# A change to a kernel

A Trainium2 kernel in Tile for eight cores. Each change is traced through the code before it is run; then its result is given, and at the end why.

## The inputs

From the reference program:

~~~python
kernel_name = 'mk_prb_d1_jaxref_r4_1b7da6'
~~~

The reference program's inputs, by name, type and shape, before any split over the cores:

~~~text
L0_attn_hidden_states: bfloat16 [1, 2048, 1024]
L0_attn_in_proj_w: bfloat16 [10304, 1024]
L0_attn_conv_weight: bfloat16 [6144, 4]
L0_attn_conv_bias: bfloat16 [6144]
L0_attn_dt_bias: bfloat16 [64]
L0_attn_A_log: bfloat16 [64]
L0_attn_D: bfloat16 [64]
L0_attn_norm_weight: bfloat16 [4096]
L0_attn_out_proj_w: bfloat16 [1024, 4096]
L0_ffn_W_base: bfloat16 [1024, 1024]
L0_ffn_b_base: bfloat16 [1024]
L0_ffn_W_router: bfloat16 [8, 1024]
L0_ffn_A: bfloat16 [8, 16, 1024]
L0_ffn_B: bfloat16 [8, 1024, 16]
~~~

## The kernel

This version passes the check below.

~~~python
import concourse.bass as bass
import concourse.tile as tile
from concourse import mybir
from concourse.masks import make_identity
BF = mybir.dt.bfloat16
F32 = mybir.dt.float32
ALU = mybir.AluOpType
ACT = mybir.ActivationFunctionType
ALL = ("core_a", "core_b", "hbm")
RG = [list(range(8))]
L = 2048
DM = 1024
W = 512
NW = L // W
T = W // 8
Q = 128
NQ = W // Q
KT = DM // 128
NT = 6
EPS = 1e-5
PIECES = [(0, 0, 4), (1, 0, 4), (2, 0, 4), (3, 0, 2), (3, 2, 1), (3, 3, 1)]
LOADS = {0: [4], 1: [5], 2: [6, 7], 3: [8], 5: [9], 6: [10, 11], 7: [12, 13], 9: [14], 10: [15]}
EARLY = {6: [10], 8: [12], 10: [15]}
DIFF_AT = {0: [4], 1: [5], 2: [6], 3: [7], 4: [8], 5: [9], 7: [11], 8: [13], 9: [14]}
EXP_AT = {0: [2], 1: [3, 4], 2: [5], 4: [6], 5: [7, 8], 6: [9, 10], 8: [11], 9: [12, 13], 10: [14, 15]}
NSEM = NW + 2 + 2 * len(PIECES)
EXPS, SILU = "natural_log_exp_and_others", "silu_and_others"
def input_shard_spec():
    return {
        "L0_attn_A_log": (ALL,),
        "L0_attn_D": (ALL,),
        "L0_attn_norm_weight": (ALL,),
        "L0_attn_out_proj_w": (None, ALL),
        "L0_ffn_W_base": (ALL, None),
        "L0_ffn_b_base": (ALL,),
        "L0_ffn_B": (None, ALL, None),
    }
def kernel(tc, ins, outs):
    nc = tc.nc
    V, S, P, PE, SP = nc.vector, nc.scalar, nc.gpsimd, nc.tensor, nc.sync
    hs = ins["L0_attn_hidden_states"]
    in_w = ins["L0_attn_in_proj_w"]
    cw, cb = ins["L0_attn_conv_weight"], ins["L0_attn_conv_bias"]
    out = outs[0]
    pid = SP.partition_id()
    from contextlib import ExitStack
    with ExitStack() as es:
        const = es.enter_context(tc.sbuf_pool(name="const", bufs=1))
        keep = es.enter_context(tc.sbuf_pool(name="keep", bufs=1))
        xn = [keep.tile([128, 8, KT, T], BF, name=f"xn{w}") for w in range(NW)]
        recv = [keep.tile([128, 8, NQ, 128], BF, name=f"recv{w}") for w in range(2)]
        g0 = keep.tile([128, 8, KT, T], BF, name="g0")
        hwt_all = keep.tile([128, 8, NW, T], BF, name="hwt_all")
        rdt = keep.tile([128, 8, 2, 8], F32, name="rdt")
        wo = keep.tile([128, 4, DM], BF, name="wo")
        wbt = keep.tile([128, KT + 1, 128], BF, name="wbt")
        resb = keep.tile([128, NW * NQ, 128], BF, name="resb")
        ps = es.enter_context(tc.psum_pool(name="ps", bufs=1))
        def bank(name, tag, dtype=F32, shape=None, bufs=1):
            return ps.tile(shape or [128, 512], dtype, name=name, tag=tag, bufs=bufs)
        ident = const.tile([128, 128], BF, name="ident")
        make_identity(nc, ident[:])
        identf = const.tile([128, 128], F32, name="identf")
        make_identity(nc, identf[:])
        one = const.tile([128, 1], BF, name="one")
        P.memset(one[:], 1.0)
        carry = const.tile([128, NT, 3], BF, name="carry")
        P.memset(carry[:], 0.0)
        onet = const.tile([128, 1], F32, name="onet")
        V.memset(onet[:], 1.0)
        mhalf = const.tile([128, 1], F32, name="mhalf")
        V.memset(mhalf[:], -0.5)
        ET = mybir.EngineType
        es.enter_context(tc.manual_schedule(engines={ET.Activation, ET.Pool, ET.SP}))
        wa = es.enter_context(tc.sbuf_pool(name="wa", bufs=2))
        cc = es.enter_context(tc.collective(
            replica_groups=RG, sems=NSEM,
            shared_outs=[t[:] for t in (*xn, *recv, g0, hwt_all, rdt)]))
        free_sems = list(cc.sems)
        def exchange(out, in_, **pattern):
            sem = free_sems.pop(0)
            inc = cc.remote_dma_broadcast_einops(out, in_, remote_sem=sem, **pattern)
            cc.wait_inc(sem, inc, acquire=[out])
        sstack = ExitStack()
        st = sstack.enter_context(tc.sbuf_pool(name="st", bufs=1))
        ident2 = st.tile([128, 2, 2, 128], F32, name="ident2")
        tri2 = st.tile([128, 2, 2, 128], F32, name="tri2")
        def build(t, sgns):
            P.memset(t[:], 0.0)
            for b in range(2):
                P.memset(t[64 * b:64 * b + 64, b], 1.0)
                for r in range(2):
                    blk = t[64 * b:64 * b + 64, b, r, :]
                    for sgn in sgns:
                        P.affine_select(out=blk, in_=blk, compare_op=ALU.is_ge, fill=0.0,
                                        base=-sgn * 64 * r, pattern=[[sgn, 128]], channel_multiplier=-sgn)
        build(tri2, (1,))
        xr = []
        for q in range(2):
            t = st.tile([128, DM], BF, name=f"xr{q}")
            SP.dma_start(out=t[:],
                         in_=hs[0].rearrange("(w r) c -> w r c", r=W)[2 * q:2 * q + 2, bass.ds(pid * T, T), :])
            xr.append(t)
        dtr_raw = st.tile([72, DM], BF, name="dtr_raw")
        S.dma_start(out=dtr_raw[0:64, :], in_=in_w[10240:10304, :])
        S.dma_start(out=dtr_raw[64:72, :], in_=ins["L0_ffn_W_router"][:, :])
        dtb = const.tile([128, 64], BF, name="dtb")
        S.dma_start(out=dtb[:], in_=ins["L0_attn_dt_bias"][:].partition_broadcast(128))
        alog = const.tile([128, 8], BF, name="alog")
        S.dma_start(out=alog[:], in_=ins["L0_attn_A_log"][:].partition_broadcast(128))
        a_raw = st.tile([128, DM], BF, name="a_raw")
        S.dma_start(out=a_raw[:], in_=ins["L0_ffn_A"][:, :, :].rearrange("e r d -> (e r) d"))
        raw = {}
        def load_rows(c, base):
            t = st.tile([128, DM], BF, name=f"raw{c}", tag="raw", bufs=6)
            SP.dma_start(out=t[:], in_=in_w[bass.ds(base, 128), :])
            raw[c] = t
        row_base = {c: pid * 512 + (4096 + c * 128) for c in range(4)}
        row_base[4] = pid * 128 + 8192
        row_base[5] = pid * 128 + 9216
        for c in range(4):
            row_base[6 + c] = pid * 512 + c * 128
        order = (4, 5, 0, 1, 2, 3)
        for c in order:
            load_rows(c, row_base[c])
        cwb = const.tile([128, NT, 4], BF, name="cwb")
        cbb = const.tile([128, NT], BF, name="cbb")
        SP.dma_start(out=cwb[:, 0:4, :], in_=cw[bass.ds(pid * 512, 512), :].rearrange("(a p) k -> p a k", p=128))
        SP.dma_start(out=cwb[:, 4, :], in_=cw[bass.ds(pid * 128 + 4096, 128), :])
        SP.dma_start(out=cwb[:, 5, :], in_=cw[bass.ds(pid * 128 + 5120, 128), :])
        SP.dma_start(out=cbb[:, 0:4], in_=cb[bass.ds(pid * 512, 512)].rearrange("(a p) -> p a", p=128))
        SP.dma_start(out=cbb[:, 4:5], in_=cb[bass.ds(pid * 128 + 4096, 128)].rearrange("(a p) -> p a", p=128))
        SP.dma_start(out=cbb[:, 5:6], in_=cb[bass.ds(pid * 128 + 5120, 128)].rearrange("(a p) -> p a", p=128))
        nwb = const.tile([128, 4], BF, name="nwb")
        SP.dma_start(out=nwb[:], in_=ins["L0_attn_norm_weight"][:].rearrange("(a p) -> p a", p=128))
        dsb = const.tile([128, 4], BF, name="dsb")
        for h in range(2):
            SP.dma_start(out=dsb[64 * h:64 * h + 64, :],
                         in_=ins["L0_attn_D"][:].rearrange("(j two) -> two j", two=2)[h, :].partition_broadcast(64))
        for c in (6, 7, 8, 9):
            load_rows(c, row_base[c])
        wo_raw = st.tile([128, KT, 512], BF, name="wo_raw")
        for h in range(2):
            SP.dma_start(out=wo_raw[:, 4 * h:4 * h + 4, :],
                         in_=ins["L0_attn_out_proj_w"][512 * h:512 * h + 512, :].rearrange("(a p) i -> p a i", p=128))
        wb_raw = st.tile([128, DM], BF, name="wb_raw", tag="raw", bufs=6)
        SP.dma_start(out=wb_raw[:], in_=ins["L0_ffn_W_base"][:, :])
        bm_raw = st.tile([128, 8, 16], BF, name="bm_raw")
        SP.dma_start(out=bm_raw[:], in_=ins["L0_ffn_B"][:, :, :].rearrange("e o r -> o e r"))
        bias = const.tile([128, 128], BF, name="bias")
        SP.dma_start(out=bias[:], in_=ins["L0_ffn_b_base"][:].partition_broadcast(128))
        startup = es.enter_context(ExitStack())
        startup.enter_context(tc.manual_schedule(engines={ET.PE, ET.DVE}))
        S.preload_act_table_set(EXPS)
        def evac(dst, src, on_act):
            if on_act:
                S.activation(dst, src, ACT.Copy)
            else:
                V.tensor_copy(out=dst, in_=src)
        def transpose_rows(src_of, n, name, tag):
            tp = bank(name, tag, BF, [128, KT, 128], bufs=2 if tag in ("acc", "out") else 1)
            for k in range(KT):
                PE.transpose(tp[:, k, :n], src_of(k), ident[:n, :n])
            return tp
        win = {}
        def make_win(c, tag, on_act):
            tp = transpose_rows(lambda k: raw[c][:, 128 * k:128 * k + 128], 128, "tpw", tag)
            win[c] = keep.tile([128, KT, 128], BF, name=f"win{c}")
            evac(win[c][:], tp[:], on_act)
        def norm_stats(q, halves):
            if 0 in halves:
                norm[q] = [st.tile([128, 2, 6], F32, name="stats", bufs=2)]
            stats = norm[q][0]
            for j in halves:
                V.bn_stats(stats[:, j, :], xr[q][:, 512 * j:512 * j + 512])
            if 1 in halves:
                mv = st.tile([128, 2], F32, name="mv", bufs=2)
                V.bn_aggr(mv[:], stats[:].rearrange("p a b -> p (a b)"))
                rs = st.tile([128, 1], F32, name="rs", bufs=2)
                V.tensor_scalar(out=rs[:], in0=mv[:, 1:2], scalar1=EPS, scalar2=None, op0=ALU.add)
                P.tensor_tensor(out=rs[:], in0=rs[:], in1=mhalf[:], op=ALU.pow)
                norm[q] += [mv, rs]
        def norm_apply(q, tag):
            _, mv, rs = norm[q]
            xq = xr[q]
            V.tensor_scalar(out=xq[:], in0=xq[:], scalar1=mv[:, 0:1], scalar2=rs[:], op0=ALU.subtract, op1=ALU.mult)
            tp = bank("tpx", tag, BF, [128, KT, 2, T])
            for k in range(KT):
                PE.transpose(tp[:, k, :, :].rearrange("p a b -> p (a b)"), xq[:, 128 * k:128 * k + 128], ident[:])
            return tp
        def norm_out(q, tp):
            m = mine[q] = st.tile([128, 2, KT, T], BF, name=f"mine{q}")
            V.tensor_copy(out=m[:, 0], in_=tp[:, :, 0, :])
            S.activation(m[:, 1], tp[:, :, 1, :], ACT.Copy)
        def gather_xn(w):
            exchange(xn[w][:], mine[w // 2][:, w % 2], repeat="R p k f -> S p R k f")
        def project_mine(q):
            hp = bank("hp", "out", F32, [128, 200], bufs=2)
            for k in range(KT):
                for j in range(2):
                    PE.matmul(hp[64 * j:64 * j + 64, :], mine[q][:, j, k, :], art[:, k, :],
                              start=(k == 0), stop=(k == KT - 1))
            return hp
        def step_sizes(q):
            z = st.tile([128, 64], F32, name="z", bufs=2)
            V.tensor_tensor(out=z[:], in0=hps[q][:, 128:192], in1=dtbf[:], op=ALU.add)
            e = st.tile([128, 64], F32, name="ze", bufs=2)
            V.tensor_scalar(out=e[:], in0=z[:], scalar1=-1.0, scalar2=None, op0=ALU.mult)
            V.tensor_tensor(out=e[:], in0=e[:], in1=z[:], op=ALU.min)
            S.activation(e[:], e[:], ACT.Exp)
            S.activation(e[:], e[:], ACT.Ln, bias=onet[:])
            return z, e
        def step_out(q, z, e):
            V.scalar_tensor_tensor(out=sdt[:, :, q, :], in0=z[:].rearrange("p (s h) -> p s h", s=8), scalar=0.0,
                                   in1=e[:].rearrange("p (s h) -> p s h", s=8), op0=ALU.max, op1=ALU.add)
        def router_exp(q):
            hp = hps[q]
            lg = st.tile([128, 8], F32, name="lg", bufs=2)
            V.tensor_copy(out=lg[:], in_=hp[:, 192:200])
            m8 = st.tile([128, 8], F32, name="m8", bufs=2)
            V.max(out=m8[:], in_=lg[:])
            nm = st.tile([128, 1], F32, name="nm", bufs=2)
            V.tensor_scalar(out=nm[:], in0=m8[:, 0:1], scalar1=-1.0, scalar2=None, op0=ALU.mult)
            ex = st.tile([128, 9], F32, name="ex", bufs=2)
            S.activation(ex[:, 0:8], lg[:], ACT.Exp, bias=nm[:])
            S.activation(ex[:, 8:9], m8[:, 1:2], ACT.Exp, bias=nm[:])
            return lg, m8, ex
        def router_weights(q, lg, m8, ex):
            den = st.tile([128, 1], F32, name="den", bufs=2)
            V.tensor_scalar(out=den[:], in0=ex[:, 8:9], scalar1=1.0, scalar2=0.5, op0=ALU.add, op1=ALU.mult)
            V.reciprocal(den[:], den[:])
            wt = st.tile([128, 8], F32, name="wt", bufs=2)
            V.scalar_tensor_tensor(out=wt[:], in0=lg[:], scalar=m8[:, 1:2], in1=ex[:, 0:8], op0=ALU.is_ge, op1=ALU.mult)
            V.tensor_scalar(out=wt[:], in0=wt[:], scalar1=den[:], scalar2=None, op0=ALU.mult)
            hw = st.tile([128, 8, 16], BF, name="hw", bufs=2)
            V.tensor_tensor(out=hw[:], in0=hps[q][:, 0:128].rearrange("p (e r) -> p e r", e=8),
                            in1=wt[:].unsqueeze(2).to_broadcast([128, 8, 16]), op=ALU.mult)
            return hw
        def router_out(q, hw):
            tp = bank("tph", "tr", BF, [128, 128])
            PE.transpose(tp[:], hw[:].rearrange("p e r -> p (e r)"), ident[:])
            V.tensor_copy(out=hwt[:, 2 * q:2 * q + 2, :].rearrange("p a b -> p (a b)"), in_=tp[:])
        def whole(src, mat, name):
            pt = bank(name, "misc", F32, [128, 2, NQ, 16])
            view = src[:].rearrange("p (j r) q h -> p r j (q h)", r=2)
            for b in range(2):
                for r in range(2):
                    PE.matmul(pt[:, b], mat[:, b, r, :], view[:, r], start=(r == 0), stop=(r == 1))
            return pt
        def heads(t, w, j):
            return t[:, w % 2, j, 8 * (w // 2):8 * (w // 2) + 8]
        art = st.tile([128, KT, 200], BF, name="art")
        sdt = st.tile([128, 8, 2, 8], F32, name="sdt")
        hwt = st.tile([128, NW, T], BF, name="hwt")
        da = const.tile([128, 8, 2, 8], F32, name="da")
        dtc = const.tile([128, 2, NQ, 16], F32, name="dtc")
        cum = const.tile([128, 2, NQ, 16], F32, name="cum")
        cts = st.tile([128, 128], F32, name="cts")
        dram = es.enter_context(tc.tile_pool(name="dram", bufs=1, space=bass.MemoryType.DRAM))
        dr = dram.tile([128, 128], F32, name="dr")
        norm, mine, hps = {}, {}, {}
        conv_out, gates = {}, {}
        cums, es_eb, es_E, es_end = {}, {}, {}, {}
        chunks = [(w, j) for w in range(NW) for j in range(NQ)]
        def proj(w, c):
            acc = bank("acc", "acc", bufs=2)
            for k in range(KT):
                PE.matmul(acc[:], win[c][:, k, :], xn[w][:, :, k, :], start=(k == 0), stop=(k == KT - 1))
            return acc
        def unit(w, c):
            conv(w, c, *conv_in(w, c, proj(w, c)))
        def conv_in(w, c, acc):
            if w not in conv_out:
                conv_out[w] = wa.tile([128, NT, W], BF, name="cv")
            h = wa.tile([128, 3 + W], BF, name="h")
            S.activation(h[:, 3:], acc[:], ACT.Copy)
            pr = wa.tile([128, 4, W], BF, name="pr")
            S.activation(pr[:, 3, :], acc[:], ACT.Identity, scale=cwf[:, c, 3:4])
            if w == 0:
                S.activation(pr[:, 2, 1:W], acc[:, 0:W - 1], ACT.Identity, scale=cwf[:, c, 2:3])
                P.memset(pr[:, 2, 0:1], 0.0)
                P.memset(h[:, 0:3], 0.0)
                P.tensor_copy(out=carry[:, c, :], in_=h[:, W:W + 3])
            return h, pr
        def conv(w, c, h, pr):
            if w:
                V.tensor_copy(out=h[:, 0:3], in_=carry[:, c, :])
                if w + 1 < NW:
                    V.tensor_copy(out=carry[:, c, :], in_=h[:, W:W + 3])
            for k in range(3 if w else 2):
                V.tensor_scalar(out=pr[:, k, :], in0=h[:, k:k + W], scalar1=cwf[:, c, k:k + 1], scalar2=None,
                                op0=ALU.mult)
            V.tensor_tensor(out=pr[:, 0:2, :], in0=pr[:, 0:2, :], in1=pr[:, 2:4, :], op=ALU.add)
            V.tensor_tensor(out=conv_out[w][:, c, :], in0=pr[:, 0, :], in1=pr[:, 1, :], op=ALU.add)
        def silu(w, c):
            t = conv_out[w]
            S.activation(t[:, c, :], t[:, c, :], ACT.Silu, bias=cbf[:, c:c + 1])
        def gate(w, c):
            if w not in gates:
                gates[w] = wa.tile([128, 4, W], BF, name="sg")
            acc = proj(w, 6 + c)
            S.activation(gates[w][:, c, :], acc[:], ACT.Silu)
        def decay_load(n):
            if n >= len(chunks):
                return
            w, j = chunks[n]
            row = (w % 2) * 64 + j * 16 + (w // 2) * 8
            cumb = wa.tile([128, 8, Q], F32, name="cumb", bufs=3)
            SP.dma_start(out=cumb[:], in_=dr[row:row + 8, :].partition_broadcast(128))
            cums[n] = [cumb, None]
        def decay_diff(n):
            if n >= len(chunks):
                return
            cumb = cums[n][0]
            cumd = cums[n][1] = wa.tile([128, 8, Q], F32, name="cumd", bufs=2)
            P.tensor_tensor(out=cumd[:], in0=cumb[:],
                            in1=heads(cum, *chunks[n]).unsqueeze(2).to_broadcast([128, 8, Q]), op=ALU.subtract)
            P.affine_select(out=cumd[:], in_=cumd[:], compare_op=ALU.is_ge, fill=-1.0e30, base=0,
                            pattern=[[0, 8], [1, Q]], channel_multiplier=-1)
        def decay_exp(n):
            if n >= len(chunks):
                return
            cumb, cumd = cums.pop(n)
            pool, bufs = (wa, 2) if n % 6 < 2 else (wb2, 4)
            eb = pool.tile([128, 8, Q], BF, name="eb", bufs=bufs)
            S.activation(eb[:], cumb[:], ACT.Exp)
            E = pool.tile([128, 8, Q], BF, name="E", bufs=bufs)
            S.activation(E[:], cumd[:], ACT.Exp)
            es_eb[chunks[n]], es_E[chunks[n]] = eb, E
            if n > 1:
                chunk_ends(*chunks[n])
        def chunk_ends(w, j):
            ends = es_end[w, j] = wa.tile([128, 2, 8], BF, name="ends", bufs=6)
            V.tensor_copy(out=ends[:, 0, :], in_=es_eb[w, j][:, :, Q - 1])
            V.tensor_copy(out=ends[:, 1, :], in_=es_E[w, j][:, :, Q - 1])
        def residual(w):
            rw = resb[:, NQ * w:NQ * w + NQ, :]
            P.tensor_tensor(out=rw, in0=rw, in1=bias[:].unsqueeze(1).to_broadcast([128, NQ, 128]), op=ALU.add)
        def ffn(w):
            fp = bank("fp", "out" if w + 1 < NW else "acc", F32, [128, NQ, 128], bufs=2)
            for t in range(NQ):
                for k in range(KT + 1):
                    for r in range(2):
                        lhs = xn[w][:, 2 * t + r, k, :] if k < KT else hwt_all[:, 2 * t + r, w, :]
                        PE.matmul(fp[64 * r:64 * r + 64, t, :], lhs, wbt[:, k, :], start=(k == 0), stop=(k == KT))
            rw = resb[:, NQ * w:NQ * w + NQ, :]
            with tc.issue_after(state["ygi"].ins) if w + 1 < NW else ExitStack():
                V.tensor_tensor(out=rw, in0=fp[:], in1=rw, op=ALU.add)
        state, states, ready, sends, squares = {}, {}, {}, {}, {}
        sent, done, stores = [], [], []
        piece_of = {(w, j): (n, w, j0, nj) for n, (w, j0, nj) in enumerate(PIECES) for j in range(j0, j0 + nj)}
        def prep(w, j):
            cv = conv_out[w]
            sl = slice(j * Q, j * Q + Q)
            eb, E = es_eb[w, j], es_E[w, j]
            dx = wb2.tile([128, 4, Q], BF, name="dx", bufs=3)
            if (w, j) not in es_end:
                chunk_ends(w, j)
            both = bank("tps", "tr", F32, [128, 448])
            tp = both[:, 0:320].bitcast(BF).rearrange("p (a b) -> p a b", a=5)
            cbp = both[:, 320:448]
            PE.matmul(cbp, cv[:, 4, sl], cv[:, 5, sl], start=True, stop=True)
            for c in range(5):
                PE.transpose(tp[:, c, :], cv[:, c, sl], ident[:])
            xdt = wb2.tile([128, 8, 64], BF, name="xdt", bufs=3)
            state["xdti"] = V.tensor_tensor(out=xdt[:], in0=tp[:, 0:4, :].rearrange("p a (b c) -> p (a b) c", b=2),
                            in1=heads(dtc, w, j).unsqueeze(2).to_broadcast([128, 8, 64]), op=ALU.mult)
            bt = wb2.tile([128, 128], BF, name="bt", bufs=3)
            S.activation(bt[:], tp[:, 4, :], ACT.Copy)
            cbs = wb2.tile([128, 128], BF, name="cbs")
            S.activation(cbs[:], cbp, ACT.Copy)
            first = (w == 0 and j == 0)
            last = (w == NW - 1 and j == NQ - 1)
            ce = xw = None
            if not first:
                ce = eb
                V.tensor_tensor(out=ce[:], in0=eb[:], in1=cv[:, 5, sl].unsqueeze(1).to_broadcast([128, 8, Q]),
                                op=ALU.mult)
            M = E
            V.tensor_tensor(out=M[:], in0=E[:], in1=cbs[:].unsqueeze(1).to_broadcast([128, 8, Q]), op=ALU.mult)
            if not last:
                xw = wb2.tile([128, 8, 64], BF, name="xw", bufs=3)
                P.tensor_tensor(out=xw[:], in0=xdt[:], in1=es_end[w, j][:, 1, :].unsqueeze(2).to_broadcast([128, 8, 64]), op=ALU.mult)
            P.tensor_tensor(out=dx[:], in0=cv[:, 0:4, sl], in1=dsb[:].unsqueeze(2).to_broadcast([128, 4, Q]), op=ALU.mult)
            ready[w, j] = (eb, dx, xdt, bt, M, ce, xw)
        def main_y(w, j):
            eb, dx, xdt, bt, M, ce, xw = ready.pop((w, j))
            first = ce is None
            before = states.pop((w, j), None)
            yp = bank("yp", "Y", F32, [128, 4, Q])
            for p4 in range(4):
                for hh in range(2):
                    h = 2 * p4 + hh
                    PE.matmul(yp[64 * hh:64 * hh + 64, p4, :], xdt[:, h, :], M[:, h, :], start=True, stop=first)
                if not first:
                    for hh in range(2):
                        h = 2 * p4 + hh
                        PE.matmul(yp[64 * hh:64 * hh + 64, p4, :], before[:, h, :], ce[:, h, :],
                                  start=False, stop=True)
            y = wb2.tile([128, 4, Q], BF, name="y")
            V.tensor_tensor(out=y[:], in0=yp[:], in1=dx[:], op=ALU.add)
            state[w, j] = (y, None)
            if w + 1 < NW or j:
                gated(w, j)
        def gated(w, j):
            y = state[w, j][0]
            yg = wb2.tile([128, 4, Q], BF, name="yg")
            state["ygi"] = V.tensor_tensor(out=yg[:], in0=y[:], in1=gates[w][:, :, j * Q:j * Q + Q], op=ALU.mult)
            state[w, j] = (y, yg)
        def main_s(w, j):
            eb, dx, xdt, bt, M, ce, xw = ready[w, j]
            if xw is None:
                return
            sp = bank("sp", "S", F32, [128, 8, 64])
            PE.matmul(sp[:].rearrange("p a b -> p (a b)"), bt[:], xw[:].rearrange("p a b -> p (a b)"),
                      start=True, stop=True)
            sn = wb2.tile([128, 8, 64], F32, name="sn", bufs=1)
            if ce is None:
                V.tensor_copy(out=sn[:], in_=sp[:])
            else:
                V.tensor_tensor(out=sn[:], in0=state["dec"][:], in1=sp[:], op=ALU.add)
            n = NQ * w + j + 1
            sb = states[chunks[n]] = wb2.tile([128, 8, 64], BF, name="sb", bufs=3)
            state["sbi"] = V.tensor_copy(out=sb[:], in_=sn[:])
            if n + 1 < len(chunks):
                dec = state["dec"] = wb2.tile([128, 8, 64], F32, name="dec", bufs=1)
                P.tensor_tensor(out=dec[:], in0=sn[:],
                                in1=es_end[chunks[n]][:, 0, :].unsqueeze(2).to_broadcast([128, 8, 64]), op=ALU.mult)
        def square(w, j):
            ysq = squares[w, j] = wb2.tile([128, 4, Q], BF, name="ysq", bufs=2)
            S.activation(ysq[:], state[w, j][0][:], ACT.Square)
        def variance(w, j):
            if (w, j) not in squares:
                square(w, j)
            ysq = squares.pop((w, j))
            vp = bank("vp", "misc", F32, [128, 1])
            for i in range(4):
                PE.matmul(vp[:], ysq[:, i, :], one[:], start=(i == 0), stop=(i == 3))
            rs = wb2.tile([128, 1], F32, name="rsd")
            V.tensor_scalar(out=rs[:], in0=vp[:], scalar1=1.0 / 512.0, scalar2=EPS, op0=ALU.mult, op1=ALU.add)
            P.tensor_tensor(out=rs[:], in0=rs[:], in1=mhalf[:], op=ALU.pow)
            state["rs", w, j] = rs
        def post(w, j):
            n, _, j0, nj = piece_of[w, j]
            y, yg = state.pop((w, j))
            rs = state.pop(("rs", w, j))
            if j == j0:
                if w + 1 < NW:
                    sends[n] = wb2.tile([128, 8, nj, 128], BF, name="send", tag="send", bufs=1)[:]
                else:
                    sends[n] = g0[:].rearrange("p r k t -> p (r k t)")[:, 1024 * j0:1024 * (j0 + nj)].rearrange(
                        "p (s t c) -> p s t c", s=8, t=nj)
            send = sends[n]
            for h in range(2):
                op = bank("op", "out", F32, [128, 4, 128], bufs=2)
                for i in range(4):
                    PE.matmul(op[:].rearrange("p a b -> p (a b)"), yg[:, i, :], wo[:, i, 512 * h:512 * h + 512],
                              start=(i == 0), stop=(i == 3))
                dst = send[:, 4 * h:4 * h + 4, j - j0, :]
                if h == 0 and (w + 1 < NW or j + 1 == NQ):
                    V.tensor_scalar(out=dst, in0=op[:], scalar1=rs[:], scalar2=None, op0=ALU.mult)
                else:
                    S.activation(dst, op[:], ACT.Identity, scale=rs[:])
            if j == j0 + nj - 1:
                r = recv[w % 2][:, :, j0:j0 + nj, :]
                sent.append((r, send))
        def send_partials():
            if sent:
                r, send = sent.pop(0)
                exchange(r, send, rearrange="R p S t c -> S p R t c")
        def final(n):
            w, j0, nj = PIECES[n]
            rw = resb[:, NQ * w + j0:NQ * w + j0 + nj, :]
            rv = recv[w % 2][:, :, j0:j0 + nj, :]
            o = wb2.tile([128, nj, 128], BF, name="o", tag=f"o{min(nj * 10 + j0, 40)}", bufs=1)
            if n != 5:
                with tc.issue_after(state["ygi"].ins) if w + 1 < NW - 1 else ExitStack():
                    V.tensor_tensor(out=rv[:, 0:4], in0=rv[:, 0:4], in1=rv[:, 4:8], op=ALU.add)
                    eng = P if n in (1, 2) else V
                    for m in (2, 1):
                        eng.tensor_tensor(out=rv[:, 0:m], in0=rv[:, 0:m], in1=rv[:, m:2 * m], op=ALU.add)
                    eng.tensor_tensor(out=o[:], in0=rv[:, 0], in1=rw, op=ALU.add)
            else:
                fp = bank("fo", "out", F32, [128, nj, 128], bufs=2)
                for r in range(8):
                    PE.matmul(fp[:].rearrange("p a b -> p (a b)"), ident[:], rv[:, r].rearrange("p a b -> p (a b)"),
                              start=(r == 0), stop=(r == 7))
                V.tensor_tensor(out=o[:], in0=fp[:], in1=rw, op=ALU.add)
            buf = xn[w - 1] if w else g0
            g = buf[:].rearrange("p r k t -> p (r k t)")[:, 1024 * j0:1024 * (j0 + nj)].rearrange(
                "p (t r c) -> p t r c", r=8, t=nj)
            done.append((g, o, w, j0, nj))
        def send_output():
            if done:
                g, o, *where = done.pop(0)
                exchange(g, o[:], repeat="R p t c -> S p t R c")
                stores.append((g, *where))
        def store():
            if not stores:
                return
            g, w, j0, nj = stores.pop(0)
            t0 = w * W + j0 * 128
            SP.dma_start(out=out[0, t0:t0 + nj * 128, :].rearrange("(t p) c -> p t c", p=128),
                         in_=g.rearrange("p t r c -> p t (r c)"))
        def run_exps(n, a=0, b=2):
            for i in EXP_AT.get(n, ())[a:b]:
                decay_exp(i)
        def run_diffs(n):
            for i in DIFF_AT.get(n, ()):
                decay_diff(i)
        av = const.tile([128, 8], F32, name="av")
        S.activation(av[:], alog[:], ACT.Exp)
        tp = transpose_rows(lambda k: dtr_raw[:, 128 * k:128 * k + 128], 72, "tpd", "Y")
        evac(art[:, :, 128:200], tp[:, :, 0:72], True)
        tp = transpose_rows(lambda k: a_raw[:, 128 * k:128 * k + 128], 128, "tpa", "S")
        evac(art[:, :, 0:128], tp[:], True)
        norm_stats(0, (0, 1))
        norm_stats(1, (0,))
        tp0 = norm_apply(0, "tr")
        norm_stats(1, (1,))
        make_win(4, "acc", True)
        norm_out(0, tp0)
        gather_xn(0)
        build(ident2, (1, -1))
        tp1 = norm_apply(1, "misc")
        dtbf = const.tile([128, 64], F32, name="dtbf")
        V.tensor_copy(out=dtbf[:], in_=dtb[:])
        make_win(5, "acc", False)
        norm_out(1, tp1)
        make_win(0, "Y", False)
        hps[0] = project_mine(0)
        hps[1] = project_mine(1)
        z0 = step_sizes(0)
        z1 = step_sizes(1)
        make_win(1, "S", True)
        step_out(0, *z0)
        step_out(1, *z1)
        exchange(rdt[:], sdt[:], rearrange="R p S q h -> S p R q h")
        gather_xn(1)
        acc4 = proj(0, 4)
        make_win(2, "Y", False)
        r0 = router_exp(0)
        r1 = router_exp(1)
        make_win(3, "S", False)
        cwf = const.tile([128, NT, 4], F32, name="cwf")
        V.tensor_copy(out=cwf[:], in_=cwb[:])
        cbf = const.tile([128, NT], F32, name="cbf")
        V.tensor_copy(out=cbf[:], in_=cbb[:])
        in4 = conv_in(0, 4, acc4)
        in5 = conv_in(0, 5, proj(0, 5))
        V.tensor_scalar(out=av[:], in0=av[:], scalar1=-1.0, scalar2=None, op0=ALU.mult)
        V.tensor_tensor(out=da[:], in0=rdt[:], in1=av[:].unsqueeze(1).unsqueeze(1).to_broadcast([128, 8, 2, 8]),
                        op=ALU.mult)
        pt = whole(da, tri2, "cp")
        V.tensor_copy(out=cum[:], in_=pt[:])
        hw0 = router_weights(0, *r0)
        ct = bank("ct", "misc", F32, [128, 128])
        PE.transpose(ct[:], cum[:].rearrange("p a b c -> p (a b c)"), identf[:])
        V.tensor_copy(out=cts[:], in_=ct[:])
        in0 = conv_in(0, 0, proj(0, 0))
        conv(0, 4, *in4)
        hw1 = router_weights(1, *r1)
        SP.dma_start(out=dr[:], in_=cts[:])
        decay_load(0)
        decay_load(1)
        conv(0, 5, *in5)
        in1 = conv_in(0, 1, proj(0, 1))
        decay_diff(0)
        router_out(0, hw0)
        router_out(1, hw1)
        exchange(hwt_all[:], hwt[:], repeat="R p w f -> S p R w f")
        conv(0, 0, *in0)
        in2 = conv_in(0, 2, proj(0, 2))
        decay_diff(1)
        pt = whole(rdt, ident2, "dtp")
        make_win(6, "Y", False)
        decay_exp(0)
        conv(0, 1, *in1)
        V.tensor_copy(out=dtc[:], in_=pt[:])
        in3 = conv_in(0, 3, proj(0, 3))
        conv(0, 2, *in2)
        decay_load(2)
        decay_exp(1)
        SP.dma_start(out=resb[:], in_=hs[0, :, bass.ds(pid * 128, 128)].rearrange("(a p) c -> p a c", p=128))
        make_win(7, "S", False)
        nw = const.tile([128, 4], F32, name="nw")
        V.tensor_copy(out=nw[:], in_=nwb[:])
        wot = {}
        def wo_rows(i):
            wot[i] = transpose_rows(lambda k: wo_raw[:, k, 128 * i:128 * i + 128], 128, "tpo", "out")
        def wo_out(i):
            V.tensor_scalar(out=wo[:, i, :], in0=wot.pop(i)[:].rearrange("p k a -> p (k a)"), scalar1=nw[:, i:i + 1],
                            scalar2=None, op0=ALU.mult)
        conv(0, 3, *in3)
        wo_rows(0)
        wo_rows(1)
        S.preload_act_table_set(SILU)
        make_win(8, "Y", False)
        silu(0, 4)
        silu(0, 5)
        silu(0, 0)
        silu(0, 1)
        make_win(9, "S", False)
        wo_out(0)
        wo_out(1)
        gate(0, 0)
        silu(0, 2)
        wo_rows(2)
        wo_out(2)
        wo_rows(3)
        wo_out(3)
        silu(0, 3)
        gate(0, 1)
        gather_xn(2)
        gather_xn(3)
        tp = transpose_rows(lambda k: wb_raw[:, 128 * k:128 * k + 128], 128, "tpb", "out")
        V.tensor_copy(out=wbt[:, 0:KT, :], in_=tp[:])
        tp = bank("tpm", "out", BF, [128, 128], bufs=2)
        PE.transpose(tp[:], bm_raw[:].rearrange("p e r -> p (e r)"), ident[:])
        V.tensor_copy(out=wbt[:, KT, :], in_=tp[:])
        sstack.close()
        wb2 = es.enter_context(tc.sbuf_pool(name="wb2", bufs=2, reuse_waits="tile"))
        decay_load(3)
        decay_diff(2)
        prep(0, 0)
        gate(0, 2)
        prep(0, 1)
        gate(0, 3)
        decay_diff(3)
        startup.close()
        for w in range(NW - 1):
            for j in range(NQ):
                n = NQ * w + j
                for i in LOADS.get(n, ()):
                    decay_load(i)
                store()
                for i in EARLY.get(n, ()):
                    decay_diff(i)
                main_s(w, j)
                main_y(w, j)
                if n:
                    variance(*chunks[n - 1])
                if j == 0:
                    S.preload_act_table_set(EXPS)
                    run_exps(n)
                    unit(w + 1, 4)
                    if w:
                        post(w - 1, NQ - 1)
                    unit(w + 1, 5)
                    if w == 0:
                        ffn(w)
                    run_diffs(n)
                    send_partials()
                elif j == 1:
                    run_exps(n)
                    unit(w + 1, 0)
                    prep(w, 2)
                    post(w, 0)
                    unit(w + 1, 1)
                    residual(w)
                    run_diffs(n)
                elif j == 2:
                    unit(w + 1, 2)
                    prep(w, 3)
                    run_exps(n, 0, 1)
                    unit(w + 1, 3)
                    run_exps(n, 1, 2)
                    post(w, 1)
                    if w + 2 < NW:
                        ffn(w + 1)
                    run_diffs(n)
                    if w == 1:
                        final(0)
                        send_output()
                else:
                    S.preload_act_table_set(SILU)
                    if w == NW - 2:
                        for c in (4, 5, 0, 1, 2, 3):
                            silu(w + 1, c)
                        post(w, 2)
                        final(w - 1)
                        send_output()
                        residual(w + 1)
                        prep(w + 1, 0)
                        gate(w + 1, 0)
                        variance(w, 3)
                        prep(w + 1, 1)
                        post(w, 3)
                        gate(w + 1, 1)
                        send_partials()
                        continue
                    silu(w + 1, 4)
                    silu(w + 1, 5)
                    gate(w + 1, 0)
                    silu(w + 1, 0)
                    silu(w + 1, 1)
                    gate(w + 1, 1)
                    silu(w + 1, 2)
                    silu(w + 1, 3)
                    post(w, 2)
                    run_diffs(n)
                    gate(w + 1, 2)
                    prep(w + 1, 0)
                    gate(w + 1, 3)
                    prep(w + 1, 1)
        es.enter_context(tc.manual_schedule(engines={ET.PE, ET.DVE}))
        w = NW - 1
        store()
        main_s(w, 0)
        main_y(w, 0)
        prep(w, 2)
        square(w, 0)
        gate(w, 2)
        main_s(w, 1)
        variance(w, 0)
        gate(w, 3)
        gated(w, 0)
        store()
        main_y(w, 1)
        square(w, 1)
        main_s(w, 2)
        prep(w, 3)
        post(w, 0)
        variance(w, 1)
        final(2)
        send_output()
        main_y(w, 2)
        square(w, 2)
        post(w, 1)
        variance(w, 2)
        main_y(w, 3)
        square(w, 3)
        store()
        send_partials()
        post(w, 2)
        variance(w, 3)
        send_partials()
        post(w, 3)
        send_partials()
        ffn(w)
        for n in (3, 4, 5):
            final(n)
            send_output()
            store()
~~~

## The check

Each version is built for the chip and then run in the instruction-level simulator with its race detector on. The run must end, and the outputs must be finite and agree with the reference within bounds. A version can fail by a data race, a semaphore race, a deadlock, NaN or inf, wrong values, a read of memory that it has not written, or a refusal by the build. The simulator fills memory that was never written with NaN and refuses most reads of bytes that still belong to an earlier tile. Tile gives a tile its slot at its first write; tiles of one tag take their slots in the order in which the code first writes them, while other ready work may be reordered; a deadlock over slots is found when the kernel is built.

## Change 1, to the kernel above

~~~diff
--- before.py
+++ after.py
@@ -343,8 +343,10 @@
                     for r in range(2):
                         lhs = xn[w][:, 2 * t + r, k, :] if k < KT else hwt_all[:, 2 * t + r, w, :]
                         PE.matmul(fp[64 * r:64 * r + 64, t, :], lhs, wbt[:, k, :], start=(k == 0), stop=(k == KT))
+            if w + 1 == NW:
+                return fp
             rw = resb[:, NQ * w:NQ * w + NQ, :]
-            with tc.issue_after(state["ygi"].ins) if w + 1 < NW else ExitStack():
+            with tc.issue_after(state["ygi"].ins):
                 V.tensor_tensor(out=rw, in0=fp[:], in1=rw, op=ALU.add)
         state, states, ready, sends, squares = {}, {}, {}, {}, {}
         sent, done, stores = [], [], []
@@ -468,28 +470,30 @@
             if sent:
                 r, send = sent.pop(0)
                 exchange(r, send, rearrange="R p S t c -> S p R t c")
-        def final(n):
+        def levels(n, eng, *ms):
+            w, j0, nj = PIECES[n]
+            rv = recv[w % 2][:, :, j0:j0 + nj, :]
+            for m in ms:
+                eng.tensor_tensor(out=rv[:, 0:m], in0=rv[:, 0:m], in1=rv[:, m:2 * m], op=ALU.add)
+        def finish(n, eng=None, total=None):
             w, j0, nj = PIECES[n]
             rw = resb[:, NQ * w + j0:NQ * w + j0 + nj, :]
-            rv = recv[w % 2][:, :, j0:j0 + nj, :]
             o = wb2.tile([128, nj, 128], BF, name="o", tag=f"o{min(nj * 10 + j0, 40)}", bufs=1)
-            if n != 5:
-                with tc.issue_after(state["ygi"].ins) if w + 1 < NW - 1 else ExitStack():
-                    V.tensor_tensor(out=rv[:, 0:4], in0=rv[:, 0:4], in1=rv[:, 4:8], op=ALU.add)
-                    eng = P if n in (1, 2) else V
-                    for m in (2, 1):
-                        eng.tensor_tensor(out=rv[:, 0:m], in0=rv[:, 0:m], in1=rv[:, m:2 * m], op=ALU.add)
-                    eng.tensor_tensor(out=o[:], in0=rv[:, 0], in1=rw, op=ALU.add)
-            else:
-                fp = bank("fo", "out", F32, [128, nj, 128], bufs=2)
-                for r in range(8):
-                    PE.matmul(fp[:].rearrange("p a b -> p (a b)"), ident[:], rv[:, r].rearrange("p a b -> p (a b)"),
-                              start=(r == 0), stop=(r == 7))
-                V.tensor_tensor(out=o[:], in0=fp[:], in1=rw, op=ALU.add)
+            if total is None:
+                total = recv[w % 2][:, 0, j0:j0 + nj, :]
+            (eng or V).tensor_tensor(out=o[:], in0=total, in1=rw, op=ALU.add)
             buf = xn[w - 1] if w else g0
             g = buf[:].rearrange("p r k t -> p (r k t)")[:, 1024 * j0:1024 * (j0 + nj)].rearrange(
                 "p (t r c) -> p t r c", r=8, t=nj)
             done.append((g, o, w, j0, nj))
+        def partial_sum(n):
+            w, j0, nj = PIECES[n]
+            rv = recv[w % 2][:, :, j0:j0 + nj, :]
+            fp = bank("fo", "out", F32, [128, nj, 128], bufs=2)
+            for r in range(8):
+                PE.matmul(fp[:].rearrange("p a b -> p (a b)"), ident[:], rv[:, r].rearrange("p a b -> p (a b)"),
+                          start=(r == 0), stop=(r == 7))
+            return fp[:]
         def send_output():
             if done:
                 g, o, *where = done.pop(0)
@@ -670,7 +674,9 @@
                         ffn(w + 1)
                     run_diffs(n)
                     if w == 1:
-                        final(0)
+                        with tc.issue_after(state["ygi"].ins):
+                            levels(0, V, 4, 2, 1)
+                            finish(0)
                         send_output()
                 else:
                     S.preload_act_table_set(SILU)
@@ -678,8 +684,8 @@
                         for c in (4, 5, 0, 1, 2, 3):
                             silu(w + 1, c)
                         post(w, 2)
-                        final(w - 1)
-                        send_output()
+                        with tc.issue_after(state["ygi"].ins):
+                            levels(1, V, 4)
                         residual(w + 1)
                         prep(w + 1, 0)
                         gate(w + 1, 0)
@@ -688,6 +694,9 @@
                         post(w, 3)
                         gate(w + 1, 1)
                         send_partials()
+                        levels(1, P, 2, 1)
+                        finish(1, P)
+                        send_output()
                         continue
                     silu(w + 1, 4)
                     silu(w + 1, 5)
@@ -722,7 +731,9 @@
         prep(w, 3)
         post(w, 0)
         variance(w, 1)
-        final(2)
+        levels(2, V, 4, 2)
+        levels(2, P, 1)
+        finish(2, P)
         send_output()
         main_y(w, 2)
         square(w, 2)
@@ -737,8 +748,17 @@
         send_partials()
         post(w, 3)
         send_partials()
-        ffn(w)
-        for n in (3, 4, 5):
-            final(n)
-            send_output()
-            store()
+        fp = ffn(w)
+        levels(3, V, 4, 2, 1)
+        rw = resb[:, NQ * w:, :]
+        V.tensor_tensor(out=rw, in0=fp[:], in1=rw, op=ALU.add)
+        finish(3)
+        send_output()
+        store()
+        levels(4, V, 4, 2, 1)
+        finish(4)
+        send_output()
+        store()
+        finish(5, total=partial_sum(5))
+        send_output()
+        store()
~~~

### Trace

1. Hunks in order.
 - `ffn`: for `w + 1 == NW` it returns the PSUM tile `fp` (tag "acc") before the add into `resb`; other windows keep the add under `issue_after`.
 - `final` is divided into `levels(n, eng, *ms)` (in-place halving in `recv[w % 2]`), `finish(n, eng, total)` (writes `o`, appends to `done`) and `partial_sum(5)` (PE sum into tag "out").
 - Window 1, j == 2: `levels(0, V, 4, 2, 1)` and `finish(0)` under `issue_after`.
 - Window 2, j == 3: `levels(1, V, 4)` stays early; `levels(1, P, 2, 1)`, `finish(1, P)` and `send_output()` move behind `send_partials()`.
 - Tail, piece 2: V does 4 and 2, Pool does 1 and the finish.
 - Tail, end: `levels(3, ...)` precedes the add of `fp` into `resb[:, 12:]`; pieces 4 and 5 are unrolled.

2. `ffn`. Calls are `ffn(0)` at w=0 j=0, `ffn(w + 1)` at j=2 for w=0 and 1, and `ffn(3)` in the tail. Only the last takes `return fp`. Could another caller lose its add? `ffn(0..2)` have `w + 1` of 1, 2 and 3, none equal to 4, so they go on to `issue_after` and the add. `state["ygi"]` exists then because `main_y(w, j)` ran before in the same iteration. The unconditional `issue_after` is therefore the old behaviour for those windows.

3. Does the returned `fp` survive until its read? It is a [128, 4, 128] F32 tile: 2048 bytes, one bank of tag "acc" with two slots. After `ffn(3)` no line calls `proj`, so no later tile asks for "acc". `partial_sum(5)` uses "out". The tags still total acc 2, out 2, tr, Y, S and misc: 8 banks. The late V add reads one PSUM operand and one SBUF operand, which is legal: the Trainium skill's PSUM page allows VectorE one PSUM tensor input.

4. Is `resb` complete when `finish(3)` reads it? The tail has `w = NW - 1`, so `resb[:, NQ * w:, :]` is rows 12 to 15, shape [128, 4, 128], the same as `fp`. `residual(3)` ran at w=2 j=3 on Pool. `finish(3)` reads rows 12:14, `finish(4)` row 14 and `finish(5)` row 15, all after the V add. Tile tracks the read-after-write on `resb`. All four rows hold their values.

5. `levels` arithmetic. For n=0: m=4 adds 4:8 into 0:4, m=2 adds 2:4 into 0:2, m=1 adds 1 into 0. The eight contributions are in slot 0. For n=1, V does 4, then Pool 2 and 1; for n=2, V does 4 and 2, then Pool 1; for n=3 and n=4, V does 4, 2 and 1. No level is missing or repeated. Destination `rv[:, 0:m]` and second source `rv[:, m:2m]` are disjoint, and the first source equals the destination. Rounding steps are the same bf16 steps as before.

6. Are the Pool operands legal? They are `recv`, `resb` and `o`, all SBUF bf16. `finish(5, total=partial_sum(5))` has a PSUM operand, but `eng` is None there, so V runs it. The Trainium skill forbids PSUM to GpSimd; no Pool call gets PSUM. Pool chains of levels keep the partition fixed, and V to Pool is a tracked dependency.

7. `issue_after` in the two loop places. The former condition on the piece's window was true for pieces 0 and 1 and false for 2 and above. The new code wraps `levels(0)`/`finish(0)` and `levels(1, V, 4)`. For piece 1, `ygi` comes from `main_y(2, 3)`, where `w + 1 < NW` calls `gated`, and its xdt, gates and y are produced without `levels(1)`. The edge points backward in program order, so no cycle. Pool instructions of piece 1 need no such edge.

8. The moved exchange. The order was partial 1, output 1, partial 2; now it is partial 1, partial 2, output 1. Do the queues still match? `sent` holds piece 2 only when `send_partials()` pops; `done` holds piece 1 when `send_output()` pops. `free_sems.pop(0)` gives every core the same semaphore for the same exchange, since all run one program. The count is 4 xn + rdt + hwt_all + 6 partials + 6 outputs = 18, against NSEM = 4 + 2 + 12 = 18. No semaphore is shared between two exchanges.

9. Can partial 2 or partial 3 land on `recv` bytes still being read? Partial 2 goes to `recv[0]`, whose readers are `levels(0)`/`finish(0)` at w=1. Partial 3 goes to `recv[1]`, whose last readers now are Pool's `levels(1, P, 2, 1)` and `finish(1, P)`. Locally they precede the piece 3 exchange in program order. Across cores, receipt of partial 2 formerly implied that a peer had already got through piece 1, and that implication is lost. So does anything else hold the sender? The buffers are given to `tc.collective(... shared_outs=...)`, and a collective issues ready signals for which its peers wait. A destination's ready signal follows its local accessors, which include the Pool reads. The implementation of `cc` is not printed, so this closes on that mechanism rather than on printed code; it leaves some risk of class B.

10. Could the new order deadlock? On Pool at w=2 j=3, from `residual(3)` on: `residual(3)`, `prep(3, 0)`, `variance(2, 3)`, `prep(3, 1)`, the partial 2 exchange, levels 1, finish 1, the output 1 exchange. Partial 2 needs `post(2, 3)`, made by PE, V and S from `yg` and `rs`; `rs` is Pool's pow from `variance(2, 3)`, earlier in the queue. Nothing in that chain needs output 1. Levels 1 needs partial 1, sent at w=2 j=0 by all cores. Output 1 targets `xn[0]`, whose readers finished with window 0. No cycle forms.

11. Slots for `o`. Pieces 0, 1 and 2 have nj=4, so tag "o40" with one slot. Piece 1's `o` is first written by Pool after output 0's read of it, piece 2's after output 1's. The order of first writes is 0, 1, 2, as written. Pieces 3, 4 and 5 use o20, o12 and o13. `send` has one slot too, and piece 2 is its last user since window 3 packs into `g0`.

12. Stores. At the tail's first `store()`, `stores` holds piece 1 because `send_output()` ran before `continue`. The second call finds nothing and returns. The third, after `square(w, 3)`, takes piece 2. The last three follow pieces 3, 4 and 5. Each piece reaches `out` once, and `SP.dma_start` reads `g` only after its acquire.

13. Tail DVE order, manual. `levels(3)` waits for partial 3, which every core sends before `ffn(3)`. Delaying the `fp` add behind it blocks nobody: PE's `partial_sum(5)` needs an "out" slot, freed by `post`'s evictions earlier on V and S, and partial 5, sent before too. No wait points backward.

14. Weighing: the values are identical, the operands are legal, the queues line up and no cycle appears. The riskiest access is Pool's later read of `recv[1]` before partial 3 arrives, closed by `shared_outs` readiness and by finish 1 preceding the piece 3 exchange. A race there is possible but not shown. The forecast is a pass.

Verdict before the run: it passes the check (chance of passing: 83 in 100).

### Result

The version failed with a data race.

~~~text
concourse.bass_interp.WorkerRaceCondition: Worker process crashed during simulation: 1 (exit code 1), 2 (exit code 1), 3 (exit code 1), 4 (exit code 1), 5 (exit code 1), 6 (exit code 1), 7 (exit code 1), 8 (exit code 1)
Worker 1 raised bass_rust.RaceCondition: Multi-core race on recv1_107: prior op issued by core 0, current op issued by core 2 (detected on core 0)
WRITE(recv1_107) without proper synchronization with prior op READ(recv1_107) which is core 0 Pool instruction #138, but this WRITE is only synchronized with core 0 Pool instructions through #135.
Prior Instruction I-2591 :  PL TensorTensor wait:S[DMAHOSTGEN1_88]>=48 out=[dt.bfloat16@recv1_107_set:[[4096, 128], [1, 1024]]] in=[dt.bfloat16@recv1_107_set:[[4096, 128], [1, 1024]], dt.bfloat16@recv1_107_set+1024:[[4096, 128], [1, 1024]]] op=AluOpType.add  update:S[Pool_88]++1 layer=timed_kernel
Current Instruction I-2826 :  PL RemoteDMABroadcastHostgenTriggerAnt wait:S[Activation_88]>=204 out=[dt.bfloat16@recv1_107_set:[[4096, 128], [512, 8], [1, 256]]] in=[dt.bfloat16@g0_108_set:[[4096, 128], [1, 2048]]] contiguous_bytes=512 remote_sem=113 remote_sem_name=collective_12_88 local_sem_update=SyncUpdate(sync_type='semaphore', id=132, ant_name='DMAHOSTGEN1_88', update_mode='sem-add-imm', update_value=16, update_reg=None) src_stride_d=512 src_stride_i=262144 src_stride_j=0 dst_stride_s=1024 dst_stride_i=262144 dst_stride_j=0 dim_i=128 dim_j=1 dst_shared=False cce=0 cce_dtype=0 replica_gro [cut]
Prior Instruction Traceback:
File "kernel.py", line 697, in kernel
levels(1, P, 2, 1)
File "kernel.py", line 477, in levels
eng.tensor_tensor(out=rv[:, 0:m], in0=rv[:, 0:m], in1=rv[:, m:2 * m], op=ALU.add)
Current Instruction Traceback:
File "kernel.py", line 745, in tile_ow
~~~

## Trying a fix

The prior READ is core 0's Pool #138, the m=2 add of `levels(1, P, 2, 1)`. The current WRITE is core 2's send from `g0`, 2048 elements, `collective_12`: partial 3, into the same `recv[1]`. It is ordered after core 0's Pool only through #135, likely up to partial 2's send. Core 2's Pool waits for every partial 2 through piece 2's adds. Formerly each core sent partial 2 after its piece 1 adds; the moved lines put them after it, so step 9's lost implication was real. Partial 3 must now follow every peer's output 1, which follows its adds. The plain `cc.wait_inc` holds no engine; only the store waits. Blocking that exchange keeps partial 2 first and also covers partials 4 and 5. The traceback's end is cut.

~~~diff
--- before.py
+++ after.py
@@ -78,8 +78,8 @@
             shared_outs=[t[:] for t in (*xn, *recv, g0, hwt_all, rdt)]))
         free_sems = list(cc.sems)
-        def exchange(out, in_, **pattern):
+        def exchange(out, in_, block=False, **pattern):
             sem = free_sems.pop(0)
             inc = cc.remote_dma_broadcast_einops(out, in_, remote_sem=sem, **pattern)
-            cc.wait_inc(sem, inc, acquire=[out])
+            cc.wait_inc(sem, inc, acquire=[out], block_collective=block)
         sstack = ExitStack()
         st = sstack.enter_context(tc.sbuf_pool(name="st", bufs=1))
@@ -495,8 +495,8 @@
                           start=(r == 0), stop=(r == 7))
             return fp[:]
-        def send_output():
+        def send_output(block=False):
             if done:
                 g, o, *where = done.pop(0)
-                exchange(g, o[:], repeat="R p t c -> S p t R c")
+                exchange(g, o[:], block=block, repeat="R p t c -> S p t R c")
                 stores.append((g, *where))
         def store():
@@ -697,5 +697,5 @@
                         levels(1, P, 2, 1)
                         finish(1, P)
-                        send_output()
+                        send_output(block=True)
                         continue
                     silu(w + 1, 4)
~~~

Each core's output 1 follows its last read of piece 1 in `recv[1]`, and the Pool wait puts all eight outputs before partials 3, 4 and 5. Every core sends output 1 before it waits, needing only partial 1 and already queued work, so no cycle appears. Semaphores stay at 18 and no tile is added. The remaining risks are `acquire` together with `block_collective=True`, and a changed DVE order that exposes another race. Chance of passing: 81 in 100.

The patched version passed the check.

The run confirms that Pool's wait for every core's output 1 orders partial 3 after the peers' piece 1 reads, and that `acquire=` and `block_collective=True` work together; the patched version was not run on a chip. It is a real cure and keeps partial 2 first. The wait stands earlier than it must: Pool is held before its part of `prep(3, 2)` and of piece 2's adds, though partial 3 is the first send that needs the wait. A later wait was not tried.

## Why change 1 failed

A push needs a chain from the receiver's reads to the sender's trigger, and here the plain `wait_inc` of output 1 holds this core's later accesses of the `acquire` buffer, not its push of partial 3. In the passing kernel `final(w - 1)` and its `send_output()` stood before `send_partials()`, so partial 2 carried the proof. The run shows a missing order and no overwritten byte. Much of window 3 stands between core 2's partial 2 and its partial 3, but that work does not wait for core 0's piece 1 reads.

The trace in hindsight. Step 9 went wrong. It found the exact pair and noted that "that implication is lost", then closed it with "A destination's ready signal follows its local accessors, which include the Pool reads". That mechanism was assumed. The printed `exchange` makes only `remote_dma_broadcast_einops` and `cc.wait_inc(sem, inc, acquire=[out])`, and the trigger in the message shows just a wait on `Activation_88`. "Locally they precede the piece 3 exchange" covers core 0's own send, not core 2's.

Step 14 repeats the false closure and calls the race "possible but not shown". Step 8 checks queues and semaphore identity correctly, yet does not ask what the swapped order proves to a peer. The counts of steps 3, 8 and 11 hold: 8 banks, 18 semaphores, the `o` tags.

To carry over. When a change moves reads of a remotely written buffer behind a send, look for a wait that holds the trigger of the sender's next push into that buffer, directly or through a chain, and whose count the reader's core raises, directly or through other cores, only after those reads.
